# A change to a kernel

A Trainium2 kernel in Tile. Each change is traced through the code before it is run; then its result is given, and at the end why.

## The kernel

This version passes the check below.

~~~python
import math
from contextlib import ExitStack
import concourse.bass as bass
import concourse.tile as tile
from concourse import mybir
from concourse.bass import ds, ts
from concourse.masks import make_identity
from concourse._compat import with_exitstack
F32 = mybir.dt.float32
I32 = mybir.dt.int32
F32R = mybir.dt.float32r
F8 = mybir.dt.float8e4
AF = mybir.ActivationFunctionType
ALU = mybir.AluOpType
P = 128
EPS = 1e-5
TINY = 2.0**-126
@with_exitstack
def retention_ffn_sandwich(
    ctx: ExitStack,
    tc: tile.TileContext,
    x: bass.AP,
    wqT: bass.AP,
    wvT: bass.AP,
    woT: bass.AP,
    wgT: bass.AP,
    gamma: bass.AP,
    lnb: bass.AP,
    beta: bass.AP,
    gate_w: bass.AP,
    up_w: bass.AP,
    down_w: bass.AP,
    gate_s: bass.AP,
    up_s: bass.AP,
    down_s: bass.AP,
    out: bass.AP,
    seq: int,
):
    nc = tc.nc
    NT, D = x.shape
    I = gate_w.shape[1]
    NC = D // P
    NI = I // P
    TB = 512
    NS = TB // P
    NB = NT // TB
    const = ctx.enter_context(tc.tile_pool(name="const", bufs=1))
    wpool = ctx.enter_context(tc.tile_pool(name="weights", bufs=1))
    xpool = ctx.enter_context(tc.tile_pool(name="x", bufs=2 * NS))
    big = ctx.enter_context(tc.tile_pool(name="big", bufs=1))
    work = ctx.enter_context(tc.tile_pool(name="work", bufs=2))
    small = ctx.enter_context(tc.tile_pool(name="small", bufs=3))
    dram = ctx.enter_context(tc.tile_pool(name="dram", bufs=2 * NS, space=bass.MemoryType.DRAM))
    ps_a = ctx.enter_context(tc.tile_pool(name="ps_a", bufs=2, space=bass.MemoryType.PSUM))
    ps_f = ctx.enter_context(tc.tile_pool(name="ps_f", bufs=2, space=bass.MemoryType.PSUM))
    ps_d = ctx.enter_context(tc.tile_pool(name="ps_d", bufs=1, space=bass.MemoryType.PSUM))
    class InOrder:
        def __init__(self, engine):
            self.engine = engine
        def __getattr__(self, name):
            op = getattr(self.engine, name)
            return lambda *args, **kwargs: tc.keep_in_program_order(op(*args, **kwargs))
    pe, dve, act, pool, sp = (
        InOrder(e) for e in (nc.tensor, nc.vector, nc.scalar, nc.gpsimd, nc.sync)
    )
    def load_x(t, s, queues):
        xt = xpool.tile([P, D], F32, tag="x", name=f"x_{t}_{s}")
        w = D // len(queues)
        for h, queue in enumerate(queues):
            queue.dma_start(xt[:, ts(h, w)], x[ds(t * TB + s * P, P), ts(h, w)])
        return xt
    x_first = [load_x(0, s, [sp, act]) for s in range(NS)]
    def load_const(src, cols, name):
        t = const.tile([P, cols], F32, tag=name, name=name)
        act.dma_start(t, src)
        return t
    def load_square(src, name):
        w = wpool.tile([P, NC, D], F32, tag=name, name=name)
        v = src.rearrange("(c p) f -> p c f", p=P)
        for h in range(2):
            sp.dma_start(w[:, 2 * h : 2 * h + 2, :], v[:, 2 * h : 2 * h + 2, :])
        return w
    beta_sb = load_const(beta, NC, "beta_sb")
    wv_sb = load_square(wvT, "wv_sb")
    wq_sb = load_square(wqT, "wq_sb")
    gamma_sb = load_const(gamma, NC, "gamma_sb")
    lnb_sb = load_const(lnb, NC, "lnb_sb")
    gs_sb = load_const(gate_s, NI, "gs_sb")
    us_sb = load_const(up_s, NI, "us_sb")
    ds_sb = load_const(down_s.to_broadcast([P, D]), D, "ds_sb")
    gate_sb = wpool.tile([P, NC, I], F32R, tag="gate_sb", name="gate_sb")
    up_sb = wpool.tile([P, NC, I], F32R, tag="up_sb", name="up_sb")
    down_sb = wpool.tile([P, NI, D], F32R, tag="down_sb", name="down_sb")
    gate_v = gate_w.rearrange("(c p) f -> p c f", p=P)
    up_v = up_w.rearrange("(c p) f -> p c f", p=P)
    down_v = down_w.rearrange("(c p) f -> p c f", p=P)
    PW = 2 * NC * P
    pieces = []
    for h in range(NI // 2):
        pieces += [
            (gate_sb[:, :, ts(h, 2 * P)], gate_v[:, :, ts(h, 2 * P)]),
            (up_sb[:, :, ts(h, 2 * P)], up_v[:, :, ts(h, 2 * P)]),
            (down_sb[:, ts(h, 2), :], down_v[:, ts(h, 2), :]),
        ]
    ident = const.tile([P, P], F32, tag="ident", name="ident")
    make_identity(nc, ident)
    mean_w = const.tile([P, P], F32, tag="mean_w", name="mean_w")
    dve.memset(mean_w, 1.0 / D)
    eps_sb = const.tile([P, 1], F32, tag="eps_sb", name="eps_sb")
    dve.memset(eps_sb, EPS)
    neg_low = const.tile([P, 1], F32, tag="neg_low", name="neg_low")
    dve.memset(neg_low, -(2.0**-6))
    low_unit = const.tile([P, 1], F32, tag="low_unit", name="low_unit")
    dve.memset(low_unit, 1.5 * 2.0**14)
    neg_max = const.tile([P, 1], F32, tag="neg_max", name="neg_max")
    dve.memset(neg_max, -448.0)
    nhalf = const.tile([P, NS], F32, tag="nhalf", name="nhalf")
    dve.memset(nhalf, -0.5)
    carry = const.tile([P, NC], F32, tag="carry", name="carry")
    NF = 2 * NI
    over = const.tile([P, NF], F32, tag="over", name="over")
    lam = const.tile([P, NC], F32, tag="lam", name="lam")
    def decay():
        act.activation(lam, beta_sb, AF.Exp, scale=-math.log(2.0))
        dve.tensor_scalar(lam, lam, -1.0, 1.0, ALU.mult, ALU.add)
        dve.tensor_scalar(lam, lam, TINY, 1.0, ALU.max, ALU.min)
    def scratch(n):
        t = big.tile([P, 4, PW], F32, tag="x1n", name=f"scr_{n}", bufs=2)
        return [(t[:, 2 * j, :], t[:, 2 * j + 1, :]) for j in range(2)]
    s0, s1 = scratch(0), scratch(1)
    NFIRST = 8
    places = [(s0, s1)[n % 2][n // 2 % 2] for n in range(NFIRST)]
    places += [s1[n % 2] for n in range(len(pieces) - NFIRST)]
    freed_by = [
        max((m for m in range(n) if places[m] is places[n]), default=None)
        for n in range(len(pieces))
    ]
    def as_dst(z, n):
        return z.rearrange("p (a b) -> p a b", a=pieces[n][0].shape[1])
    def load_piece(n):
        sp.dma_start(as_dst(places[n][0], n), pieces[n][1])
    def round_weights():
        def unit(n):
            w, c = places[n]
            dve.tensor_scalar(c.bitcast(I32), w.bitcast(I32), 0x7F800000, None, ALU.bitwise_and)
            open_units.append(c)
        def finish(n):
            w, c = places[n]
            dve.tensor_tensor(w, w, c, ALU.add)
            yield
            dve.tensor_tensor(pieces[n][0], as_dst(w, n), as_dst(c, n), ALU.subtract)
            for m in range(n + 1, len(pieces)):
                if freed_by[m] == n:
                    load_piece(m)
            yield
        unit(0)
        yield
        for n in range(len(pieces)):
            early = n + 1 < NFIRST
            if not early:
                yield from finish(n)
            if n + 1 < len(pieces):
                unit(n + 1)
                yield
            if early:
                yield from finish(n)
    open_units = []
    rounding = round_weights()
    def units():
        while open_units:
            c = open_units.pop(0)
            act.activation(c, c, AF.Relu, bias=neg_low)
            act.activation(c, c, AF.Identity, scale=1.5 * 2.0**20, bias=low_unit)
    def rounds(n, now=True):
        for _ in range(n):
            next(rounding, None)
            if now:
                units()
    def find_over():
        k = 0
        for j in range(4):
            for w in (gate_sb, up_sb, down_sb):
                v = w[:, ts(j, NI // 4), :] if w is down_sb else w[:, :, ts(j, I // 4)]
                for sign in (1.0, -1.0):
                    seen = work.tile(list(v.shape), F8, tag="tok", name=f"seen_{k}", bufs=4)
                    act.activation(
                        seen, v.bitcast(F32), AF.Relu, bias=neg_max, scale=sign,
                        accum_out=over[:, k : k + 1], saturate=False,
                    )
                    k += 1
                    yield
    search = find_over()
    def pass_over():
        total = small.tile([P, 1], F32, tag="total", name="total", bufs=1)
        dve.reduce_sum(total, over, mybir.AxisListType.X)
        po = ps_tile("over_all")
        pe.matmul(po[:, :1], mean_w, total, start=True, stop=True)
        dve.tensor_scalar(total, po[:, :1], 3e38, 3e38, ALU.mult, ALU.mult)
        dve.tensor_scalar(total, total, 0.0, None, ALU.mult)
        dve.tensor_scalar(ds_sb, ds_sb, total, None, ALU.add)
    def stats(src, mv):
        st = small.tile([P, 6], F32, tag="st", name="st")
        dve.bn_stats(st, src)
        dve.bn_aggr(mv, st)
    def rstd_in_place(var, n):
        pool.tensor_scalar(var, var, EPS, 1.0, ALU.add, ALU.mult)
        pool.tensor_tensor(var, var, nhalf[:, :n], ALU.pow)
    def moments(src):
        mv = small.tile([P, 2], F32, tag="mv", name="mv")
        stats(src, mv)
        rstd_in_place(mv[:, 1:2], 1)
        return mv
    def center_scale(dst, src, mv):
        dve.tensor_scalar(dst, src, mv[:, 0:1], mv[:, 1:2], ALU.subtract, ALU.mult)
    def project(po, w, col, parts):
        for c in range(NC):
            for h, part in enumerate(parts):
                pe.matmul(
                    po, w[:, c, ts(col, P)], part[:, c, :],
                    start=(c == 0 and h == 0), stop=(c == NC - 1 and h == len(parts) - 1),
                )
    def ps_tile(name):
        return ps_a.tile([P, TB], F32, tag="pa", name=name)
    def turn(src, name):
        pt = ps_a.tile([P, NC, P], F32, tag="pa", name=name)
        for c in range(NC):
            pe.transpose(pt[:, c, :], src[:, ts(c, P)], ident)
        return pt
    class Retention:
        def __init__(self, t, xt=None):
            self.t = t
            self.xt = xt or [load_x(t, s, [sp]) for s in range(NS)]
            self.mv = small.tile([P, NS, 2], F32, tag="mv4", name=f"mv4_{t}", bufs=2)
            self.pv, self.pq, self.ret, self.g = {}, {}, {}, {}
            self.po, self.mvo, self.x1n, self.kept = {}, {}, {}, {}
        def stats(self, s):
            stats(self.xt[s], self.mv[:, s, :])
        def rstd(self, s=None):
            if s is None:
                rstd_in_place(self.mv[:, :, 1], NS)
            else:
                rstd_in_place(self.mv[:, s, 1:2], 1)
        def new_xnT(self):
            self.xnT = big.tile([P, NC, TB], F32, tag="xnT", name=f"xnT_{self.t}")
        def norm_x(self, s):
            tag, bufs = ("tok", 4) if self.t < 2 else ("xn", 2)
            xn = work.tile([P, D], F32, tag=tag, name=f"xn_{self.t}_{s}", bufs=bufs)
            center_scale(xn, self.xt[s], self.mv[:, s, :])
            self.x1n[s] = xn
        def turn_x(self, s):
            act.copy(self.xnT[:, :, ts(s, P)], turn(self.x1n.pop(s), f"ptx_{self.t}_{s}"))
        def v(self, c):
            self.pv[c] = ps_tile(f"pv_{self.t}_{c}")
            project(self.pv[c], wv_sb, c, [self.xnT])
        def scan(self, c):
            home = big if self.t == 1 and c > 1 else work
            tag, bufs = ("fuse", 3) if home is big else ("ret", 2)
            self.ret[c] = ret = home.tile([P, TB], F32, tag=tag, name=f"ret_{self.t}_{c}", bufs=bufs)
            first = (self.t * TB) % seq == 0
            dve.tensor_tensor_scan(
                ret,
                lam[:, c : c + 1].to_broadcast([P, TB]),
                self.pv.pop(c),
                0.0 if first else carry[:, c : c + 1],
                ALU.mult,
                ALU.add,
            )
            dve.tensor_copy(carry[:, c : c + 1], ret[:, TB - 1 : TB])
        def q(self, c):
            self.pq[c] = ps_tile(f"pq_{self.t}_{c}")
            project(self.pq[c], wq_sb, c, [self.xnT])
        def y_of(self, c):
            if c == 0:
                self.y = big.tile([P, NC, TB], F32, tag="y", name=f"y_{self.t}")
                self.sum = work.tile([P, TB], F32, tag="rstd", name=f"ysum_{self.t}", bufs=1)
            y = self.y
            dve.tensor_tensor(y[:, c, :], self.pq.pop(c), self.ret.pop(c), ALU.mult)
            if c == 1:
                pool.tensor_tensor(self.sum, y[:, 0, :], y[:, 1, :], ALU.add)
            elif c > 1:
                pool.tensor_tensor(self.sum, self.sum, y[:, c, :], ALU.add)
        def mean(self):
            self.mu = ps_tile(f"mu_{self.t}")
            pe.matmul(self.mu, mean_w, self.sum, start=True, stop=True)
        def center(self):
            y = self.y
            self.sum = work.tile([P, TB], F32, tag="rstd", name=f"sqsum_{self.t}", bufs=1)
            for c in range(NC):
                dve.tensor_tensor(y[:, c, :], y[:, c, :], self.mu, ALU.subtract)
                if c == 0:
                    act.activation(self.sum, y[:, 0, :], AF.Square)
                else:
                    sq = work.tile([P, TB], F32, tag="ret", name=f"sq_{self.t}_{c}")
                    act.activation(sq, y[:, c, :], AF.Square)
                    pool.tensor_tensor(self.sum, self.sum, sq, ALU.add)
        def var(self):
            var = ps_tile(f"var_{self.t}")
            pe.matmul(var, mean_w, self.sum, start=True, stop=True)
            self.sum = work.tile([P, TB], F32, tag="rstd", name=f"rstd_{self.t}", bufs=1)
            act.activation(self.sum, var, AF.Sqrt, bias=eps_sb)
        def rstd_y(self):
            dve.reciprocal(self.sum, self.sum)
        def g_of(self, c):
            pg = ps_tile(f"pg_{self.t}_{c}")
            project(pg, wg_sb, c, [self.xnT])
            self.g[c] = work.tile([P, TB], F32, tag="sg", name=f"g_{self.t}_{c}", bufs=3)
            act.activation(self.g[c], pg, AF.Silu)
        def z(self, c):
            y = self.y
            dve.scalar_tensor_tensor(
                y[:, c, :], y[:, c, :], gamma_sb[:, c : c + 1], self.sum, ALU.mult, ALU.mult
            )
            dve.scalar_tensor_tensor(
                y[:, c, :], y[:, c, :], lnb_sb[:, c : c + 1], self.g.pop(c), ALU.add, ALU.mult
            )
        def o(self, s):
            self.po[s] = ps_tile(f"po_{self.t}_{s}")
            for c in range(NC):
                pe.matmul(
                    self.po[s], self.y[:, c, ts(s, P)], wo_sb[:, c, :],
                    start=(c == 0), stop=(c == NC - 1),
                )
        def o_moments(self, s):
            self.mvo[s] = moments(self.po[s])
        def x1_of(self, s):
            self.x1n[s] = work.tile([P, D], F32, tag="tok", name=f"x1n_{self.t}_{s}", bufs=4)
            center_scale(self.x1n[s], self.po.pop(s), self.mvo[s])
            pool.tensor_tensor(self.xt[s], self.xt[s], self.x1n[s], ALU.add)
            self.kept[s] = dram.tile([P, D], F32, tag="kept", name=f"kept_{self.t}_{s}")
            sp.dma_start(self.kept[s], self.xt[s])
        def x1_moments(self, s):
            self.mvo[s] = moments(self.xt[s])
        def x1n_of(self, s):
            center_scale(self.x1n[s], self.xt[s], self.mvo.pop(s))
        def turn_x1n(self, s):
            if s == 0:
                self.x1nT = big.tile(
                    [P, 2, NC, TB], F32R, tag="x1n", name=f"x1nT_{self.t}", bufs=2
                )
                self.pt = {}
            self.pt[s] = turn(self.x1n.pop(s), f"pt1_{self.t}_{s}")
            act.copy(self.x1nT[:, 0, :, ts(s, P)], self.pt[s])
        def rest_of(self, s):
            hi, lo = self.x1nT[:, 0, :, ts(s, P)], self.x1nT[:, 1, :, ts(s, P)]
            dve.tensor_tensor(lo, self.pt.pop(s), hi, ALU.subtract)
    class Ffn:
        def __init__(self, a):
            self.t, self.kept = a.t, a.kept
            self.parts = [a.x1nT[:, 0, :, :], a.x1nT[:, 1, :, :]]
            self.f, self.g = {}, {}
        def gate(self, i):
            pg = ps_f.tile([P, TB], F32, tag="pf", name=f"pfg_{self.t}_{i}")
            project(pg, gate_sb, i, self.parts)
            self.g[i] = work.tile([P, TB], F32, tag="sg", name=f"gate_{self.t}_{i}", bufs=3)
            act.activation(self.g[i], pg, AF.Silu, scale=gs_sb[:, i : i + 1])
        def up(self, i):
            self.pu = ps_f.tile([P, TB], F32, tag="pf", name=f"pfu_{self.t}_{i}")
            project(self.pu, up_sb, i, self.parts)
        def fuse(self, i):
            g = self.g[i]
            dve.scalar_tensor_tensor(g, self.pu, us_sb[:, i : i + 1], g, ALU.mult, ALU.mult)
            f = big.tile([P, 2, TB], F32R, tag="fuse", name=f"fuse_{self.t}_{i}", bufs=3)
            act.copy(f[:, 0, :], g)
            self.f[i] = f
        def rest(self, i):
            f = self.f[i]
            dve.tensor_tensor(f[:, 1, :], self.g.pop(i), f[:, 0, :], ALU.subtract)
        def sums(self):
            self.pds = [
                ps_d.tile([P, D], F32, tag=f"pd{s}", name=f"pd_{self.t}_{s}") for s in range(NS)
            ]
        def down(self, i, tokens=None):
            f = self.f[i]
            for s in range(NS) if tokens is None else tokens:
                for h in range(2):
                    pe.matmul(
                        self.pds[s], f[:, h, ts(s, P)], down_sb[:, i, :],
                        start=(i == 0 and h == 0), stop=(i == NI - 1 and h == 1),
                    )
        def fetch(self):
            self.x1 = []
            for s in range(NS):
                x1 = xpool.tile([P, D], F32, tag="x", name=f"x1_{self.t}_{s}")
                sp.dma_start(x1, self.kept[s])
                self.x1.append(x1)
            self.d = [None] * NS
            self.mv = small.tile([P, NS, 2], F32, tag="mv4", name=f"mvd_{self.t}", bufs=2)
        def scale(self, s):
            self.d[s] = work.tile([P, D], F32, tag="tok", name=f"d_{self.t}_{s}", bufs=4)
            dve.tensor_tensor(self.d[s], self.pds[s], ds_sb, ALU.mult)
        def stats(self, s):
            stats(self.d[s], self.mv[:, s, :])
        def rstd(self, s=None):
            if s is None:
                rstd_in_place(self.mv[:, :, 1], NS)
            else:
                rstd_in_place(self.mv[:, s, 1:2], 1)
        def norm(self, s):
            center_scale(self.d[s], self.d[s], self.mv[:, s, :])
        def shift(self, s):
            mean, rstd = self.mv[:, s, 0:1], self.mv[:, s, 1:2]
            pool.tensor_scalar(mean, mean, -1.0, 1.0, ALU.mult, ALU.mult)
            pool.tensor_tensor(mean, mean, rstd, ALU.mult)
            act.activation(self.d[s], self.d[s], AF.Identity, bias=mean, scale=rstd)
        def add(self, s, engine=pool):
            engine.tensor_tensor(self.d[s], self.d[s], self.x1[s], ALU.add)
            sp.dma_start(out[ds(self.t * TB + s * P, P), :], self.d[s])
    def warm(n):
        for _ in range(n):
            pe.matmul(idle, mean_w, mean_w, start=True, stop=True)
    idle = ps_f.tile([P, P], F32, tag="pf", name="idle")
    for n in range(4):
        load_piece(n)
    wg_sb = load_square(wgT, "wg_sb")
    a = Retention(0, x_first)
    a.new_xnT()
    warm(14)
    a.stats(0)
    a.rstd(0)
    for s in range(NS):
        if s + 1 < NS:
            a.stats(s + 1)
            a.rstd(s + 1)
        a.norm_x(s)
        a.turn_x(s)
        warm(2)
    decay()
    b = Retention(1)
    wo_sb = load_square(woT, "wo_sb")
    for c in range(NC):
        a.v(c)
        a.scan(c)
        rounds((1, 2, 2, 2)[c])
        a.q(c)
        a.y_of(c)
        rounds((3, 3, 3, 0)[c])
    a.g_of(0)
    a.mean()
    for s in range(NS):
        b.stats(s)
    b.rstd()
    a.center()
    a.g_of(1)
    a.g_of(2)
    a.var()
    rounds(4)
    for s in range(NS):
        b.norm_x(s)
    rounds(2)
    a.rstd_y()
    a.g_of(3)
    b.new_xnT()
    for s in range(NS):
        b.turn_x(s)
    a.z(0)
    a.z(1)
    b.v(0)
    b.scan(0)
    a.z(2)
    a.z(3)
    b.v(1)
    b.scan(1)
    b.v(2)
    rounds(1)
    b.scan(2)
    a.o(0)
    rounds(2)
    a.o_moments(0)
    rounds(1)
    a.x1_of(0)
    b.v(3)
    b.scan(3)
    a.o(1)
    a.x1_moments(0)
    a.o_moments(1)
    a.x1n_of(0)
    a.x1_of(1)
    rounds(1)
    a.o(2)
    a.x1_moments(1)
    a.turn_x1n(0)
    a.o_moments(2)
    a.x1n_of(1)
    a.x1_of(2)
    a.rest_of(0)
    a.o(3)
    a.x1_moments(2)
    a.turn_x1n(1)
    a.o_moments(3)
    a.x1n_of(2)
    a.x1_of(3)
    a.rest_of(1)
    b.q(0)
    a.x1_moments(3)
    a.turn_x1n(2)
    b.y_of(0)
    a.x1n_of(3)
    a.rest_of(2)
    b.q(1)
    a.turn_x1n(3)
    b.y_of(1)
    a.rest_of(3)
    rounds(1)
    l = None
    for t in range(NB):
        f, n = Ffn(a), None
        for i in range(NI):
            (f if i else l).rest((i - 1) % NI) if i or l else None
            if t == 0:
                rounds(3, now=False)
            if l and i == 0:
                l.fetch()
            if l and i == 2:
                for s in range(NS):
                    l.scale(s)
            if l and i == 3:
                l.norm(0)
                l.add(0)
                l.norm(1)
                l.add(1)
            if n and i == 7:
                n.stats(2)
                n.stats(3)
                n.rstd()
                n.new_xnT()
            if b and i == 5:
                b.z(0)
            if b and i >= 9:
                b.rest_of(i - 9)
            if b and i >= 8:
                b.x1_moments(i - 8)
            f.gate(i)
            units()
            if 2 <= t * NI + i < NI + 2:
                next(search)
            if b and t == 0 and i < 2:
                b.q(i + 2)
                b.y_of(i + 2)
            if b and t > 0 and i < 3:
                b.v(i + 1)
                b.scan(i + 1)
            if l and i == 2:
                l.stats(0)
                l.stats(1)
            if b and i == 3:
                b.mean()
                b.center()
                b.g_of(0)
            if b and i == 4:
                b.var()
                b.g_of(1)
                b.rstd_y()
            if b and i == 5:
                b.g_of(2)
                b.z(1)
            if b and i == 6:
                b.g_of(3)
                b.z(2)
            if b and 7 <= i <= 10:
                b.o(i - 7)
            if b and i >= 8:
                b.x1n_of(i - 8)
            if b and 7 <= i <= 10:
                b.o_moments(i - 7)
            if n and i == 11:
                n.v(0)
                n.scan(0)
            if b and i >= 8:
                b.turn_x1n(i - 8)
            f.up(i)
            f.fuse(i)
            if 2 <= t * NI + i < NI + 2:
                next(search)
            if l and i == 2:
                l.stats(2)
                l.stats(3)
                l.rstd()
            if l and i == 3:
                l.norm(2)
                l.add(2)
                l.norm(3)
                l.add(3)
            if b and t > 0 and i < 3:
                b.q(i + 1)
                b.y_of(i + 1)
            if b and i == 6:
                b.z(3)
            if n and i == 6:
                n.stats(0)
                n.stats(1)
            if b and 7 <= i <= 10:
                b.x1_of(i - 7)
            if n and 7 <= i <= 10:
                n.norm_x(i - 7)
            if b and i == 11:
                b.rest_of(3)
            if n and i == 11:
                n.q(0)
                n.y_of(0)
            if i >= 2:
                if i == 2:
                    f.sums()
                if b or i < NI - 1:
                    f.down(i - 2)
            elif l:
                l.down(NI - 2 + i)
            if n and 7 <= i <= 10:
                n.turn_x(i - 7)
            if b and i == 5 and t + 2 < NB:
                n = Retention(t + 2)
            if t == 1 and i == 1:
                pass_over()
        l, a, b = f, b, n
    l.fetch()
    l.rest(NI - 1)
    half = NS // 2
    for i in (NI - 3, NI - 2):
        l.down(i, range(half))
    for s in range(half):
        l.down(NI - 1, [s])
    for s in range(half, NS):
        for i in (NI - 3, NI - 2, NI - 1):
            l.down(i, [s])
    for s in range(NS):
        l.scale(s)
        l.stats(s)
        l.rstd(s)
        if s:
            l.shift(s - 1)
            l.add(s - 1)
    l.shift(NS - 1)
    l.add(NS - 1, dve)
def kernel(**inputs):
    import numpy as _np
    import concourse.bacc as _bacc
    from concourse.bass_utils import run_bass_kernel_spmd as _run
    def given(name):
        return _np.asarray(inputs[name])
    def by_partition(a):
        return a.reshape(-1, P).T
    x = given("L0_attn_x")
    B, L, D = x.shape
    beta = given("L0_attn_beta")
    laid = {
        "x": x.reshape(B * L, D),
        "wqT": given("L0_attn_Wq").T,
        "wvT": given("L0_attn_Wv").T,
        "woT": given("L0_attn_Wo").T,
        "wgT": given("L0_attn_Wg").T,
        "gamma": by_partition(given("L0_attn_ln_gamma")),
        "lnb": by_partition(given("L0_attn_ln_beta")),
        "beta": by_partition(_np.repeat(beta, D // beta.shape[0])),
        "gate_w": given("L0_ffn_gate_w"),
        "up_w": given("L0_ffn_up_w"),
        "down_w": given("L0_ffn_down_w"),
        "gate_s": by_partition(given("L0_ffn_gate_scale")),
        "up_s": by_partition(given("L0_ffn_up_scale")),
        "down_s": given("L0_ffn_down_scale").reshape(1, D),
    }
    nc = _bacc.Bacc("TRN2", target_bir_lowering=False, num_devices=1)
    arrays, args = {}, []
    for name, a in laid.items():
        a = _np.ascontiguousarray(a)
        arrays[f"in_{name}"] = a
        args.append(nc.dram_tensor(f"in_{name}", a.shape, mybir.dt.from_np(a.dtype), kind="ExternalInput").ap())
    out = nc.dram_tensor("out_0", (B * L, D), F32, kind="ExternalOutput").ap()
    with tile.TileContext(nc) as tc:
        retention_ffn_sandwich(tc, *args, out, L)
    r = _run(nc, [arrays], core_ids=[0])
    return r.results[0]["out_0"].reshape(B, L, D)
~~~

## The check

Each version is built for the chip and then run in the instruction-level simulator with its race detector on. The run must end, and the outputs must be finite and agree with the reference within bounds. A version can fail by a data race, a semaphore race, a deadlock, NaN or inf, wrong values, a read of memory that it has not written, or a refusal by the build. The simulator fills memory that was never written with NaN and refuses most reads of bytes that still belong to an earlier tile. Tile gives a tile its slot at its first write; tiles of one tag take their slots in the order in which the code first writes them, while other ready work may be reordered; a deadlock over slots is found when the kernel is built.

## Change 1, to the kernel above

~~~diff
--- before.py
+++ after.py
@@ -119,6 +119,7 @@
     carry = const.tile([P, NC], F32, tag="carry", name="carry")
     NF = 2 * NI
     over = const.tile([P, NF], F32, tag="over", name="over")
+    total = const.tile([P, 1], F32, tag="total", name="total")
     lam = const.tile([P, NC], F32, tag="lam", name="lam")
     def decay():
         act.activation(lam, beta_sb, AF.Exp, scale=-math.log(2.0))
@@ -146,6 +147,7 @@
             open_units.append(c)
         def finish(n):
             w, c = places[n]
+            units()
             dve.tensor_tensor(w, w, c, ALU.add)
             yield
             dve.tensor_tensor(pieces[n][0], as_dst(w, n), as_dst(c, n), ALU.subtract)
@@ -182,7 +184,8 @@
             for w in (gate_sb, up_sb, down_sb):
                 v = w[:, ts(j, NI // 4), :] if w is down_sb else w[:, :, ts(j, I // 4)]
                 for sign in (1.0, -1.0):
-                    seen = work.tile(list(v.shape), F8, tag="tok", name=f"seen_{k}", bufs=4)
+                    tag = "ret" if k >= 6 else "xn"
+                    seen = work.tile(list(v.shape), F8, tag=tag, name=f"seen_{k}")
                     act.activation(
                         seen, v.bitcast(F32), AF.Relu, bias=neg_max, scale=sign,
                         accum_out=over[:, k : k + 1], saturate=False,
@@ -191,7 +194,6 @@
                     yield
     search = find_over()
     def pass_over():
-        total = small.tile([P, 1], F32, tag="total", name="total", bufs=1)
         dve.reduce_sum(total, over, mybir.AxisListType.X)
         po = ps_tile("over_all")
         pe.matmul(po[:, :1], mean_w, total, start=True, stop=True)
@@ -212,15 +214,16 @@
         return mv
     def center_scale(dst, src, mv):
         dve.tensor_scalar(dst, src, mv[:, 0:1], mv[:, 1:2], ALU.subtract, ALU.mult)
-    def project(po, w, col, parts):
+    def project(po, w, col, parts, tokens=slice(None)):
         for c in range(NC):
             for h, part in enumerate(parts):
                 pe.matmul(
-                    po, w[:, c, ts(col, P)], part[:, c, :],
+                    po[:, tokens], w[:, c, ts(col, P)], part[:, c, tokens],
                     start=(c == 0 and h == 0), stop=(c == NC - 1 and h == len(parts) - 1),
                 )
-    def ps_tile(name):
-        return ps_a.tile([P, TB], F32, tag="pa", name=name)
+    homes = {"pa": ps_a, "pf": ps_f, "pd0": ps_d, "pd1": ps_d, "pd2": ps_d, "pd3": ps_d}
+    def ps_tile(name, home="pa"):
+        return homes[home].tile([P, TB], F32, tag=home, name=name)
     def turn(src, name):
         pt = ps_a.tile([P, NC, P], F32, tag="pa", name=name)
         for c in range(NC):
@@ -231,7 +234,7 @@
             self.t = t
             self.xt = xt or [load_x(t, s, [sp]) for s in range(NS)]
             self.mv = small.tile([P, NS, 2], F32, tag="mv4", name=f"mv4_{t}", bufs=2)
-            self.pv, self.pq, self.ret, self.g = {}, {}, {}, {}
+            self.pv, self.pq, self.pg, self.ret, self.g = {}, {}, {}, {}, {}
             self.po, self.mvo, self.x1n, self.kept = {}, {}, {}, {}
         def stats(self, s):
             stats(self.xt[s], self.mv[:, s, :])
@@ -242,16 +245,25 @@
                 rstd_in_place(self.mv[:, s, 1:2], 1)
         def new_xnT(self):
             self.xnT = big.tile([P, NC, TB], F32, tag="xnT", name=f"xnT_{self.t}")
-        def norm_x(self, s):
+        def shift(self):
+            mean, rstd = self.mv[:, :, 0], self.mv[:, :, 1]
+            pool.tensor_scalar(mean, mean, -1.0, 1.0, ALU.mult, ALU.mult)
+            pool.tensor_tensor(mean, mean, rstd, ALU.mult)
+        def norm_x(self, s, shifted=False):
             tag, bufs = ("tok", 4) if self.t < 2 else ("xn", 2)
             xn = work.tile([P, D], F32, tag=tag, name=f"xn_{self.t}_{s}", bufs=bufs)
-            center_scale(xn, self.xt[s], self.mv[:, s, :])
+            if shifted:
+                mean, rstd = self.mv[:, s, 0:1], self.mv[:, s, 1:2]
+                act.activation(xn, self.xt[s], AF.Identity, bias=mean, scale=rstd)
+            else:
+                center_scale(xn, self.xt[s], self.mv[:, s, :])
             self.x1n[s] = xn
         def turn_x(self, s):
             act.copy(self.xnT[:, :, ts(s, P)], turn(self.x1n.pop(s), f"ptx_{self.t}_{s}"))
-        def v(self, c):
-            self.pv[c] = ps_tile(f"pv_{self.t}_{c}")
-            project(self.pv[c], wv_sb, c, [self.xnT])
+        def v(self, c, home="pa", tokens=slice(None)):
+            if c not in self.pv:
+                self.pv[c] = ps_tile(f"pv_{self.t}_{c}", home)
+            project(self.pv[c], wv_sb, c, [self.xnT], tokens)
         def scan(self, c):
             home = big if self.t == 1 and c > 1 else work
             tag, bufs = ("fuse", 3) if home is big else ("ret", 2)
@@ -266,8 +278,8 @@
                 ALU.add,
             )
             dve.tensor_copy(carry[:, c : c + 1], ret[:, TB - 1 : TB])
-        def q(self, c):
-            self.pq[c] = ps_tile(f"pq_{self.t}_{c}")
+        def q(self, c, home="pa"):
+            self.pq[c] = ps_tile(f"pq_{self.t}_{c}", home)
             project(self.pq[c], wq_sb, c, [self.xnT])
         def y_of(self, c):
             if c == 0:
@@ -300,11 +312,17 @@
             act.activation(self.sum, var, AF.Sqrt, bias=eps_sb)
         def rstd_y(self):
             dve.reciprocal(self.sum, self.sum)
-        def g_of(self, c):
-            pg = ps_tile(f"pg_{self.t}_{c}")
-            project(pg, wg_sb, c, [self.xnT])
-            self.g[c] = work.tile([P, TB], F32, tag="sg", name=f"g_{self.t}_{c}", bufs=3)
-            act.activation(self.g[c], pg, AF.Silu)
+        def gate(self, c, home="pa"):
+            self.pg[c] = ps_tile(f"pg_{self.t}_{c}", home)
+            project(self.pg[c], wg_sb, c, [self.xnT])
+        def silu(self, c):
+            home = big if self.t == 0 and c == 3 else work
+            tag = "fuse" if home is big else "sg"
+            self.g[c] = home.tile([P, TB], F32, tag=tag, name=f"g_{self.t}_{c}", bufs=3)
+            act.activation(self.g[c], self.pg.pop(c), AF.Silu)
+        def g_of(self, c, home="pa"):
+            self.gate(c, home)
+            self.silu(c)
         def z(self, c):
             y = self.y
             dve.scalar_tensor_tensor(
@@ -313,8 +331,8 @@
             dve.scalar_tensor_tensor(
                 y[:, c, :], y[:, c, :], lnb_sb[:, c : c + 1], self.g.pop(c), ALU.add, ALU.mult
             )
-        def o(self, s):
-            self.po[s] = ps_tile(f"po_{self.t}_{s}")
+        def o(self, s, home="pa"):
+            self.po[s] = ps_tile(f"po_{self.t}_{s}", home)
             for c in range(NC):
                 pe.matmul(
                     self.po[s], self.y[:, c, ts(s, P)], wo_sb[:, c, :],
@@ -348,6 +366,12 @@
             self.t, self.kept = a.t, a.kept
             self.parts = [a.x1nT[:, 0, :, :], a.x1nT[:, 1, :, :]]
             self.f, self.g = {}, {}
+            self.last = self.t == NB - 1
+            self.lag = 4 if self.last else 2
+            if self.last:
+                self.more = [
+                    big.tile([P, 2, 2, TB], F32R, tag=tag, name=f"more_{tag}") for tag in ("xnT", "y")
+                ]
         def gate(self, i):
             pg = ps_f.tile([P, TB], F32, tag="pf", name=f"pfg_{self.t}_{i}")
             project(pg, gate_sb, i, self.parts)
@@ -359,16 +383,18 @@
         def fuse(self, i):
             g = self.g[i]
             dve.scalar_tensor_tensor(g, self.pu, us_sb[:, i : i + 1], g, ALU.mult, ALU.mult)
-            f = big.tile([P, 2, TB], F32R, tag="fuse", name=f"fuse_{self.t}_{i}", bufs=3)
+            k = i % 7
+            if self.last and k > 2:
+                f = self.more[(k - 3) // 2][:, (k - 3) % 2, :, :]
+            else:
+                f = big.tile([P, 2, TB], F32R, tag="fuse", name=f"fuse_{self.t}_{i}", bufs=3)
             act.copy(f[:, 0, :], g)
             self.f[i] = f
         def rest(self, i):
             f = self.f[i]
             dve.tensor_tensor(f[:, 1, :], self.g.pop(i), f[:, 0, :], ALU.subtract)
         def sums(self):
-            self.pds = [
-                ps_d.tile([P, D], F32, tag=f"pd{s}", name=f"pd_{self.t}_{s}") for s in range(NS)
-            ]
+            self.pds = [ps_tile(f"pd_{self.t}_{s}", f"pd{s}") for s in range(NS)]
         def down(self, i, tokens=None):
             f = self.f[i]
             for s in range(NS) if tokens is None else tokens:
@@ -397,24 +423,36 @@
                 rstd_in_place(self.mv[:, s, 1:2], 1)
         def norm(self, s):
             center_scale(self.d[s], self.d[s], self.mv[:, s, :])
-        def shift(self, s):
-            mean, rstd = self.mv[:, s, 0:1], self.mv[:, s, 1:2]
-            pool.tensor_scalar(mean, mean, -1.0, 1.0, ALU.mult, ALU.mult)
-            pool.tensor_tensor(mean, mean, rstd, ALU.mult)
-            act.activation(self.d[s], self.d[s], AF.Identity, bias=mean, scale=rstd)
         def add(self, s, engine=pool):
             engine.tensor_tensor(self.d[s], self.d[s], self.x1[s], ALU.add)
+            if self.t == 0:
+                late[s] = dram.tile([P, D], F32, tag="late", name=f"late_{s}", bufs=NS)
+                sp.dma_start(late[s], self.d[s])
+            else:
+                self.store(s)
+        def store(self, s):
             sp.dma_start(out[ds(self.t * TB + s * P, P), :], self.d[s])
+    late = {}
+    def fetch_late():
+        for s in range(NS):
+            d = work.tile([P, D], F32, tag="tok", name=f"late_{s}", bufs=4)
+            sp.dma_start(d, late[s])
+            late[s] = d
+    def store_late():
+        for s in range(NS):
+            act.activation(late[s], late[s], AF.Identity, bias=total)
+            sp.dma_start(out[ds(s * P, P), :], late[s])
     def warm(n):
         for _ in range(n):
             pe.matmul(idle, mean_w, mean_w, start=True, stop=True)
-    idle = ps_f.tile([P, P], F32, tag="pf", name="idle")
+    idle = ps_d.tile([P, P], F32, tag="pd0", name="idle")
     for n in range(4):
         load_piece(n)
     wg_sb = load_square(wgT, "wg_sb")
     a = Retention(0, x_first)
     a.new_xnT()
     warm(14)
+    early, later = slice(0, TB // 2), slice(TB // 2, TB)
     a.stats(0)
     a.rstd(0)
     for s in range(NS):
@@ -423,105 +461,140 @@
             a.rstd(s + 1)
         a.norm_x(s)
         a.turn_x(s)
-        warm(2)
+        if s == 0:
+            warm(4)
+        if s == 1:
+            warm(2)
+            a.v(0, "pf", early)
+        if s == 3:
+            a.v(1, "pf", early)
     decay()
     b = Retention(1)
     wo_sb = load_square(woT, "wo_sb")
-    for c in range(NC):
-        a.v(c)
-        a.scan(c)
-        rounds((1, 2, 2, 2)[c])
-        a.q(c)
-        a.y_of(c)
-        rounds((3, 3, 3, 0)[c])
-    a.g_of(0)
-    a.mean()
-    for s in range(NS):
+    a.v(0, "pf", later)
+    a.scan(0)
+    rounds(2)
+    a.v(1, "pf", later)
+    a.scan(1)
+    a.q(0)
+    a.y_of(0)
+    rounds(2)
+    a.q(1)
+    a.y_of(1)
+    rounds(2)
+    a.v(2, "pf")
+    a.scan(2)
+    rounds(2)
+    a.q(2)
+    a.y_of(2)
+    rounds(2)
+    a.v(3, "pf")
+    a.scan(3)
+    rounds(1)
+    b.stats(0)
+    a.q(3)
+    a.y_of(3)
+    for s in range(1, NS):
         b.stats(s)
     b.rstd()
+    b.shift()
+    rounds(1)
+    a.g_of(0, "pf")
+    rounds(2)
+    a.g_of(1, "pf")
+    for s in range(NS):
+        b.norm_x(s, True)
+    a.mean()
     a.center()
-    a.g_of(1)
-    a.g_of(2)
+    a.g_of(2, "pf")
+    rounds(2)
+    a.gate(3, "pf")
+    rounds(3)
     a.var()
-    rounds(4)
-    for s in range(NS):
-        b.norm_x(s)
-    rounds(2)
     a.rstd_y()
-    a.g_of(3)
     b.new_xnT()
     for s in range(NS):
         b.turn_x(s)
+    a.silu(3)
+    b.v(0, "pf")
     a.z(0)
+    b.v(1, "pf")
     a.z(1)
-    b.v(0)
+    a.z(2)
+    b.v(2)
+    a.z(3)
     b.scan(0)
-    a.z(2)
-    a.z(3)
-    b.v(1)
+    a.o(0, "pd0")
     b.scan(1)
-    b.v(2)
     rounds(1)
     b.scan(2)
-    a.o(0)
-    rounds(2)
+    a.o(1, "pd1")
     a.o_moments(0)
     rounds(1)
     a.x1_of(0)
-    b.v(3)
+    a.o_moments(1)
+    a.x1_moments(0)
+    a.o(2, "pd2")
+    a.x1_of(1)
+    a.x1n_of(0)
+    a.turn_x1n(0)
+    a.o(3, "pd3")
+    a.o_moments(2)
+    a.x1_moments(1)
+    a.rest_of(0)
+    a.x1_of(2)
+    a.x1n_of(1)
+    a.turn_x1n(1)
+    b.v(3, "pf")
+    a.o_moments(3)
+    a.x1_moments(2)
+    a.rest_of(1)
+    a.x1_of(3)
+    a.x1n_of(2)
+    a.turn_x1n(2)
+    b.q(0, "pf")
     b.scan(3)
-    a.o(1)
-    a.x1_moments(0)
-    a.o_moments(1)
-    a.x1n_of(0)
-    a.x1_of(1)
-    rounds(1)
-    a.o(2)
-    a.x1_moments(1)
-    a.turn_x1n(0)
-    a.o_moments(2)
-    a.x1n_of(1)
-    a.x1_of(2)
-    a.rest_of(0)
-    a.o(3)
-    a.x1_moments(2)
-    a.turn_x1n(1)
-    a.o_moments(3)
-    a.x1n_of(2)
-    a.x1_of(3)
-    a.rest_of(1)
-    b.q(0)
     a.x1_moments(3)
-    a.turn_x1n(2)
+    a.rest_of(2)
     b.y_of(0)
     a.x1n_of(3)
-    a.rest_of(2)
+    a.turn_x1n(3)
     b.q(1)
-    a.turn_x1n(3)
+    a.rest_of(3)
     b.y_of(1)
-    a.rest_of(3)
     rounds(1)
+    left = [(3, 1), (2, 2), (1, 3), (2, 2), (1, 3), (2, 2), (1, 3), (3, 0)]
+    look = [2, 2, 2, 0, 2, 3, 3, 2, 2, 2, 2, 2]
     l = None
     for t in range(NB):
         f, n = Ffn(a), None
         for i in range(NI):
             (f if i else l).rest((i - 1) % NI) if i or l else None
-            if t == 0:
-                rounds(3, now=False)
+            if t == 0 and i < len(left):
+                rounds(left[i][0], now=False)
             if l and i == 0:
                 l.fetch()
             if l and i == 2:
-                for s in range(NS):
+                for s in range(NS if b else NS // 2):
                     l.scale(s)
-            if l and i == 3:
+            if l and not b and i == 3:
+                for s in range(NS // 2, NS):
+                    l.scale(s)
+            if l and b and i == 3:
                 l.norm(0)
                 l.add(0)
                 l.norm(1)
                 l.add(1)
+            if l and not b and i in (6, 7):
+                for s in range(2 * i - 12, 2 * i - 10):
+                    l.norm(s)
+                    l.add(s)
             if n and i == 7:
                 n.stats(2)
                 n.stats(3)
                 n.rstd()
+                if t == 0:
+                    n.shift()
                 n.new_xnT()
             if b and i == 5:
                 b.z(0)
@@ -531,7 +604,7 @@
                 b.x1_moments(i - 8)
             f.gate(i)
             units()
-            if 2 <= t * NI + i < NI + 2:
+            for _ in range(look[i] // 2 if t == 1 else 0):
                 next(search)
             if b and t == 0 and i < 2:
                 b.q(i + 2)
@@ -539,7 +612,7 @@
             if b and t > 0 and i < 3:
                 b.v(i + 1)
                 b.scan(i + 1)
-            if l and i == 2:
+            if l and b and i == 2:
                 l.stats(0)
                 l.stats(1)
             if b and i == 3:
@@ -565,17 +638,25 @@
             if n and i == 11:
                 n.v(0)
                 n.scan(0)
-            if b and i >= 8:
+            if b and i >= 8 and (n or i < 11):
                 b.turn_x1n(i - 8)
             f.up(i)
             f.fuse(i)
-            if 2 <= t * NI + i < NI + 2:
+            if t == 0 and i < len(left):
+                rounds(left[i][1], now=False)
+                units()
+            for _ in range((look[i] + 1) // 2 if t == 1 else 0):
                 next(search)
-            if l and i == 2:
+            if l and b and i == 2:
                 l.stats(2)
                 l.stats(3)
                 l.rstd()
-            if l and i == 3:
+            if l and not b and i in (4, 5):
+                l.stats(2 * i - 8)
+                l.stats(2 * i - 7)
+                if i == 5:
+                    l.rstd()
+            if l and b and i == 3:
                 l.norm(2)
                 l.add(2)
                 l.norm(3)
@@ -591,45 +672,56 @@
             if b and 7 <= i <= 10:
                 b.x1_of(i - 7)
             if n and 7 <= i <= 10:
-                n.norm_x(i - 7)
+                n.norm_x(i - 7, t == 0)
+            if b and not n and i == 11:
+                b.turn_x1n(3)
             if b and i == 11:
                 b.rest_of(3)
             if n and i == 11:
                 n.q(0)
                 n.y_of(0)
-            if i >= 2:
-                if i == 2:
-                    f.sums()
-                if b or i < NI - 1:
-                    f.down(i - 2)
-            elif l:
+            if i == f.lag:
+                f.sums()
+            if i >= f.lag:
+                f.down(i - f.lag)
+            elif l and i < 2:
                 l.down(NI - 2 + i)
             if n and 7 <= i <= 10:
                 n.turn_x(i - 7)
             if b and i == 5 and t + 2 < NB:
                 n = Retention(t + 2)
-            if t == 1 and i == 1:
+            if t == 2 and i == 1:
                 pass_over()
+            if t == 2 and i == 4:
+                fetch_late()
+            if t == 2 and i == 5:
+                store_late()
         l, a, b = f, b, n
     l.fetch()
     l.rest(NI - 1)
-    half = NS // 2
-    for i in (NI - 3, NI - 2):
-        l.down(i, range(half))
-    for s in range(half):
-        l.down(NI - 1, [s])
-    for s in range(half, NS):
-        for i in (NI - 3, NI - 2, NI - 1):
+    steps = range(NI - l.lag, NI)
+    for i in steps[:-1]:
+        l.down(i, [0])
+    for i in steps[:-1]:
+        l.down(i, [1])
+    for s in range(NS):
+        for i in steps[-1:] if s < 2 else steps:
             l.down(i, [s])
     for s in range(NS):
         l.scale(s)
         l.stats(s)
         l.rstd(s)
-        if s:
-            l.shift(s - 1)
-            l.add(s - 1)
-    l.shift(NS - 1)
-    l.add(NS - 1, dve)
+        if s == 1:
+            l.norm(0)
+        if s == 2:
+            l.norm(1)
+            l.add(0)
+        if s == 3:
+            l.norm(2)
+            l.add(1)
+    l.norm(3)
+    l.add(2)
+    l.add(3, dve)
 def kernel(**inputs):
     import numpy as _np
     import concourse.bacc as _bacc
~~~

### Trace

1. The diff, hunk by hunk.
- `total` moves from `small` to `const`.
- `finish` calls `units()` before its add.
- `seen` moves from tag `tok` to `xn` (k<6) and `ret` (k≥6).
- `project` gains `tokens`; `ps_tile` gains a home among `pa`, `pf`, `pd0..pd3`.
- `Retention` gains `shift`, a ScalarE `norm_x`, and `gate`/`silu`; `g_0_3` goes to tag `fuse`.
- `Ffn` gains `lag` and the `more` tiles (tags `xnT`, `y`); block 0's output goes through DRAM `late`.
- `idle` moves to `pd0`.
- The prologue is reordered with new `rounds` counts.
- The loop uses `left` and `look`; `pass_over` moves to t=2; the tail is reordered.

2. Shapes. The input sizes are not printed. `load_square` loads two halves of two chunks, so NC=4 and D=512. The loop uses i up to 11 and `look` has 12 entries summing to 24 = `NF`, so NI=12 and I=1536. `pieces` has 3 × 6 = 18 entries.

3. The steps of `round_weights`, numbered by `next` call.
- Call 1 is `unit(0)`.
- For n=0..6 (`early`), each n takes three calls: unit(n+1), add n, subtract n. n=0 is calls 2, 3, 4; n=6 is calls 20, 21, 22.
- For n≥7 the order is add, subtract, unit(n+1). n=7 is calls 23, 24, 25; n=16 is 50, 51, 52.
- n=17 has no unit: add is call 53, subtract is call 54.

4. Slots of tag `x1n` (`bufs=2`). `scr_0` and `scr_1` are both written by `load_piece(0..3)` and hold both slots.
- `places[n] = (s0, s1)[n % 2][n // 2 % 2]` gives s0 to n=0, 2, 4, 6, with n=6 on `s0[1]`.
- s1 serves n=1, 3, 5, 7 and all of 8..17.
- The third tile of the tag is `x1nT_0`, first written by `act.copy(self.x1nT[:, 0, :, ts(s, P)], self.pt[s])` in `a.turn_x1n(0)`.
- It needs a released slot. `scr_0` is released after its last access, subtract 6, call 22. `scr_1` is released far later, inside the block loop.

5. How many calls precede `a.turn_x1n(0)`?
- Passing code: 7 + 9 + 4 + 2 + 1 + 2 + 1 + 1 = 27, which is past call 22.
- New code, running total: 2 (after `a.scan(0)`), 4, 6, 8, 10 (after `a.y_of(2)`), 11 (after `a.scan(3)`), 12 (after `b.shift()`), 14 (after `a.g_of(0, "pf")`), 16, 19 (after `a.gate(3, "pf")`), 20 (after `b.scan(1)`), 21 (after `a.o_moments(0)`).
- The `rounds(1)` that followed `a.x1_of(1)` is removed. No other `rounds` stands before `a.turn_x1n(0)`.
- Call 21 is add 6. Call 22, subtract 6, is the last `rounds(1)` of the prologue, after `a.rest_of(3)` and `b.y_of(1)`.

6. Can subtract 6 run ahead of its place? It is `dve.tensor_tensor(pieces[n][0], as_dst(w, n), as_dst(c, n), ALU.subtract)`. `dve` is the `InOrder` wrapper, which passes every instruction through `tc.keep_in_program_order`. The body of that call is not printed; the wrapper's lines state program order per engine. Ahead of subtract 6 on `dve` stands `a.rest_of(0)`: `dve.tensor_tensor(lo, self.pt.pop(s), hi, ALU.subtract)`, which reads and writes `x1nT_0`. The chain:
- `rest_of(0)` needs `hi`, written by the `act.copy` into `x1nT_0`.
- That copy needs a slot of `x1n`.
- The slot of `scr_0` needs subtract 6; the slot of `scr_1` needs calls 23 onward, later still on `dve`.
- Subtract 6 comes after `rest_of(0)` on `dve`.

The chain closes on itself, with no third slot to break it. This is a deadlock over slots, the kind found when the kernel is built.

7. Total number of calls. The prologue gives 22. `left` gives 4 × 7 + 3 = 31, and `rounds` is called only for t=0, i<8. The sum is 53 against the 54 of step 3. The passing code has 28 + 36 = 64. Subtract 17, the only writer of `down_sb[:, 10:12, :]`, is never issued. Its first reader is `l.down(NI - 2 + i)` at t=1, i=0, and `find_over` reads it at j=3. This is a second fault, unwritten bytes read, but it lies after the cycle of step 6. Both come from one missing call.

8. Split projection. `a.v(0, "pf", early)` at s=1 reads tokens 0:256 of `xnT`, written by `turn_x(0)` and `turn_x(1)`. `a.v(0, "pf", later)` starts a new group in the same bank. The Trainium skill, "PSUM — Partial Sum Buffer", states that a first matmul clears the written-bits of the bank, not the data. The early group has had all four chunks by then, so its sums survive, and `a.scan(0)` follows both halves.

9. PSUM slots. The banks are `pa` 2, `pf` 2 and `pd0..pd3` 4, eight as before.
- `pf` holds pv_0_0 and pv_0_1 until `a.scan(0)` and `a.scan(1)`, both ahead of `a.v(2, "pf")`.
- pg_0_3 is held until `a.silu(3)`, which precedes `b.v(0, "pf")` and `b.v(1, "pf")`; the scans of b free those before `b.v(3, "pf")`.
- `idle` on `pd0` has its last `warm` long before `a.o(0, "pd0")`.

10. SBUF tags.
- `fuse` holds g_0_3, ret_1_2 and ret_1_3 in three slots; `a.z(3)` frees the first before fuse_0_0.
- `sg` holds g_0_0..g_0_2 in three slots.
- `more` is 2 × 2 × 512 × 4 = 8192 bytes, equal to `xnT` and `y` at 4 × 512 × 4.
- `seen` is 1536 bytes in 2048-byte slots, with the pool's `bufs=2` matching both tags.
- Growth is the small `total` tile alone.

11. Rounding order. `units()` inside `finish` drains `open_units` before the add, so `c` is complete even with `now=False`; at t=0, i=3 unit 12 (call 37) and add 12 (call 38) fall in one `rounds`, and this line covers them.

12. New operands. `shift` runs on `pool` over SBUF `mv`, and the shifted `norm_x` uses `[P, 1]` bias and scale, the form of the removed `Ffn.shift`. `n.shift()` and `norm_x(i - 7, t == 0)` are both gated on t=0. `total` is written in `pass_over` at t=2, i=1, ahead of its read in `store_late` at i=5; all 24 columns of `over` are written during t=1.

13. Weighing. Step 6 is a cycle on every schedule, given the program order on `dve`, and is met at build time. Step 7 is also certain but needs a run that reaches block 1; it would decide the result only if subtract 6 could be hoisted past `rest_of(0)`. The forecast is a deadlock over the `x1n` slots, reported by the build.

Verdict before the run: it deadlocks (chance of passing: 2 in 100).

### Result

The version deadlocked.

~~~text
DeadlockException: Deadlock detected!
Tile x1nT_0_523 (needed by I-529, InstTensorCopy from kernel.py::62) is waiting for a slot of tag 'x1n' of pool 'big' (bufs=2); all of that tag's slots are held by scr_0_138, scr_1_139.
If the tiles on a line above must be live at the same time, raise bufs= for their tag or give some of them another tag.
  line 759, in kernel: with tile.TileContext(nc) as tc:
~~~

## Trying a fix

Step 6 found this: `x1nT_0` waits in `a.turn_x1n(0)` while `scr_0` and `scr_1` fill both `bufs=2` slots of `x1n`. The removed `rounds(1)` after `a.x1_of(1)` set it off. Restoring it there supplies call 22, and also the 54th call missing in step 7.

~~~diff
--- before.py
+++ after.py
@@ -537,4 +537,5 @@
     a.o(2, "pd2")
     a.x1_of(1)
+    rounds(1)
     a.x1n_of(0)
     a.turn_x1n(0)
~~~

Subtract 6 now precedes `rest_of(0)` on `dve`, so `scr_0` is released for `x1nT_0`. The prologue makes 23 calls and `left` 31, exactly 54, so `down_sb` is complete and `scr_1` is free before `b.turn_x1n(0)` at i=8. Each weight piece is still rounded before its first reader. The remaining risk is a fault the deadlock hid in the unseen block count, chiefly `fetch_late` sharing `tok`; the patch adds no tile. Chance of passing: 90 in 100.

The patched version passed the check.

The run confirms that the build gets past the slots of `x1n` and that the outputs agree with the reference; the patched version was not run on a chip. The patch cures the fault by issuing the subtract before the waiting copy. It gives up one part of the change, the removal of that `rounds(1)`. That removal did not set off the deadlock by itself, as the try said: taken alone from the 27 calls of the passing kernel it leaves 26, still past call 22. The fault is the whole redistribution, which left 21. One more call at any `rounds` earlier in the prologue, such as the one after `a.o_moments(0)`, would also reach both counts. The run does not test the two counts separately.

## Why change 1 failed

The deciding rule comes from the message and the code: a slot returns only after its tile's last access, and `InOrder` keeps each engine in program order. Before the change, 27 calls ahead of `a.turn_x1n(0)` had already issued call 22, so the same tiles and tag were safe. A second rule concerns the total: a generator that writes the weights must be advanced through its last write. The passing kernel made 64 calls for 54 steps; the patched version makes exactly 23 + 31 = 54.

On a chip. The build stops while the instructions are being ordered, so no program exists and nothing reaches a chip.

The trace in hindsight. Steps 3 to 6 decided it; the counts 21, 22, 27, 53, 54 and 64 all hold on recount. Step 10 is false in "Growth is the small `total` tile alone": `total` only moves from `small` to `const`, so it adds nothing to SBUF. Step 2 inferred NC=4 and NI=12 from the loops, as the input sizes are not printed. Step 6 rested on the unprinted body of `keep_in_program_order`; the deadlock settles the doubt of step 13, since subtract 6 was not hoisted past `rest_of(0)`. Step 7's shortfall of one call was never run alone, because the build stopped first; the total of 54 in the patched version, which passed, agrees with it.

To carry over. When a change redistributes the calls that advance a generator such as `rounds`, number the generator's steps and check that the last access to a scratch tile is issued before any work that depends on the tile that takes its slot, where both are on an engine kept in program order. Check also that the calls add up to at least the generator's full length.
